# A change to a kernel

A Trainium2 kernel in raw Bass. Each change is traced through the code before it is run; then its result is given, and at the end why.

## The inputs

The reference program's inputs, by name, type and shape:

~~~text
L0_attn_x: float32 [16, 256, 256]
L0_attn_W_in: float32 [9248, 256]
L0_attn_conv_w: float32 [512, 1, 4]
L0_attn_conv_b: float32 [512]
L0_attn_A_log: float32 [32]
L0_attn_D_param: float32 [512]
L0_attn_dt_bias: float32 [32]
L0_attn_W_out: float32 [256, 512]
L0_ffn_gate_w: float32 [8, 256]
L0_ffn_w_up: float32 [704, 256]
L0_ffn_w_gate: float32 [704, 256]
L0_ffn_w_down: float32 [256, 704]
L0_ffn_up_A: float32 [8, 16, 256]
L0_ffn_up_B: float32 [8, 704, 16]
L0_ffn_gate_A: float32 [8, 16, 256]
L0_ffn_gate_B: float32 [8, 704, 16]
L0_ffn_down_A: float32 [8, 16, 704]
L0_ffn_down_B: float32 [8, 256, 16]
~~~

## The kernel

This version passes the check below. Parts that the changes do not touch are left out, as marked.

~~~python
import math
from contextlib import ExitStack
import concourse.bass as bass
from concourse import mybir
F32 = mybir.dt.float32
F32R = mybir.dt.float32r
ACT = mybir.ActivationFunctionType
ALU = mybir.AluOpType
AX_X = mybir.AxisListType.X
P = 128
SEQS, SEQ, DM = 16, 256, 256
TOK = SEQS * SEQ
TILES = TOK // P
KT = DM // P
H, HD, N = 32, 16, 128
DI = H * HD
CT = DI // P
TAPS = 4
GH = 4
GROUPS = H // GH
GCH = GH * HD
CPS = SEQ // P
BLK = 512
NBLK = TOK // BLK
TPB = BLK // P
E, R = 8, 16
# ... lines 27 to 32 left out
def f32(ap):
    return ap.bitcast(F32)
class Scope:
    over = []
    def __init__(self, nc, ctx, stage):
        self.nc, self.ctx, self.stage = nc, ctx, stage
    def sb(self, name, shape, dt=F32):
        return self.ctx.enter_context(self.nc.sbuf_tensor(f"{self.stage}_{name}", shape, dt))
    def bank(self, name):
        return self.ctx.enter_context(self.nc.psum_tensor(f"{self.stage}_{name}", [P, 512], F32))
    def sem(self, name):
        made = self.nc.alloc_semaphore(f"{self.stage}_{name}")
        self.over.append(made)
        return made
def three_passes(pe, out, wh, wl, xh, xl, start, stop, skip=False):
    pe.matmul(out, wh, xh, start=start, stop=False, skip_group_check=skip)
    pe.matmul(out, wh, xl, start=False, stop=False, skip_group_check=skip)
    return pe.matmul(out, wl, xh, start=False, stop=stop, skip_group_check=skip)
def at_least(eng, sem, value):
    if not isinstance(value, int) or value > 0:
        eng.wait_ge(sem, value)
# ... lines 54 to 68 left out
def stage_load_and_moments(nc, d, keep):
    with ExitStack() as ctx:
        sc = Scope(nc, ctx, "ln1")
        x_sb, mean, rstd = keep["x"], keep["mean"], keep["rstd"]
        st = sc.sb("st", [P, TILES, 6])
        al = slice(None)
        weights = Weights(sc, "w", [("val", keep["wv_h"], keep["wv_l"],
                                     [((al, al, slice(0, DI)), d["w_val"]),
                                      ((al, al, slice(DI, DI + 2 * H)), d["w_dt"])])])
        x_in = [sc.sem(f"x_in{c}") for c in range(8)]
# ... lines 79 to 104 left out
def stage_values(nc, d, keep):
    with ExitStack() as ctx:
        sc = Scope(nc, ctx, "val")
        x_sb, mean, rstd, xh, xl, dt_raw = (keep[n] for n in ("x", "mean", "rstd", "xh", "xl", "dt"))
        w_h, w_l = keep["wv_h"], keep["wv_l"]
# ... lines 110 to 121 left out
        small_in, pad_ready = sc.sem("small_in"), sc.sem("pad_ready")
# ... lines 123 to 143 left out
        def live(n):
            return not isinstance(n, int) or 0 <= n < SEQS
# ... lines 146 to 185 left out
        def _(pe):
            pe.wait_ge(small_in, 64)
            def slot(s, k):
# ... lines 189 to 197 left out
                if live(n):
                    pe.wait_ge(xlo_done, n + 1)
                    cols = bass.ds(n * SEQ, SEQ)
# ... lines 201 to 225 left out
        def _(act):
            act.wait_ge(pad_ready, 2)
            act.wait_ge(small_in, 64)
            def slot(s, k):
# ... lines 230 to 235 left out
                if live(n):
# ... lines 237 to 240 left out
                    for b in range(2):
# ... lines 242 to 244 left out
                        for ct in (2 * b, 2 * b + 1):
                            last = act.activation(acc[j][:, ct, :], ps_v[b][:, (ct % 2) * SEQ:(ct % 2 + 1) * SEQ],
                                                  ACT.Identity, bias=conv_b[:, ct:ct + 1],
                                                  scale=taps[:, ct, TAPS - 1:TAPS])
# ... lines 249 to 259 left out
                if live(m - 1):
                    o, kk = m - 1, 1 - k
# ... lines 262 to 266 left out
        def _(v):
# ... lines 268 to 274 left out
            def slot(s, k):
                n = s - 1
                if starts(s):
                    v.wait_ge(xhi_done, s + 1)
                    cols = bass.ds(s * SEQ, SEQ)
# ... lines 280 to 293 left out
                if live(s - 3):
                    o, kk = s - 3, 1 - k
# ... lines 296 to 301 left out
def stage_decay(nc, d, keep):
    with ExitStack() as ctx:
        sc = Scope(nc, ctx, "dec")
        dt, cumT = keep["dt"], keep["cumT"]
        az, ex, cum, carry = (sc.sb(n, [2 * H, TOK // 2]) for n in ("az", "ex", "cum", "carry"))
        a_log, na, ident = sc.sb("a_log", [2 * H, 1]), sc.sb("na", [2 * H, 1]), sc.sb("ident", [2 * H, 2 * H])
        ps = [sc.bank(f"ps{b}") for b in range(2)]
        small_in, ones, carry_ready, a_exp, na_done = (
            sc.sem(n) for n in ("small_in", "ones", "carry_ready", "a_exp", "na_done"))
        az_done, ex_done, ln_done, sp_done, ld_done, cum_done, tr_done, cumT_done, cum_out = (
            sc.sem(n) for n in ("az_done", "ex_done", "ln_done", "sp_done", "ld_done", "cum_done",
                                "tr_done", "cumT_done", "cum_out"))
        CH = 4
        W = TOK // 2 // CH
        HALF = TOK // 4 // P
        part = [slice(c * W, (c + 1) * W) for c in range(CH)]
        block = ctx.enter_context(nc.Block())
        @block.sync
        def _(sp):
            sp.dma_start(a_log[:], d["a_log"]).then_inc(small_in, 16)
            sp.dma_start(ident[:], d["ident"][0:2 * H, 0:2 * H]).then_inc(small_in, 16)
            by_parity = d["cum"].rearrange("h (s two l) -> two h s l", two=2, l=SEQ)
            pairs = W // SEQ
# ... lines 325 to 339 left out
        def _(act):
            for c in range(CH):
                act.wait_ge(az_done, c + 1)
                act.activation(ex[:, part[c]], az[:, part[c]], ACT.Exp).then_inc(ex_done, 1)
            act.wait_ge(small_in, 32)
            act.activation(na[:], a_log[:], ACT.Exp).then_inc(a_exp, 1)
            for c in range(CH):
                act.wait_ge(ex_done, c + 1)
                act.activation(ex[:, part[c]], ex[:, part[c]], ACT.Ln, bias=1.0).then_inc(ln_done, 1)
            act.wait_ge(na_done, 1)
            for c in range(CH):
                act.wait_ge(sp_done, c + 1)
                act.activation(dt[:, part[c]], dt[:, part[c]], ACT.Copy, scale=na[:, 0:1]).then_inc(ld_done, 1)
        @block.vector
        def _(v):
            for c in range(CH):
                v.scalar_tensor_tensor(az[:, part[c]], dt[:, part[c]], -1.0, dt[:, part[c]],
                                       ALU.mult, ALU.min).then_inc(az_done, 1)
            v.wait_ge(a_exp, 1)
            v.tensor_scalar(na[:], na[:], -1.0, None, ALU.mult).then_inc(na_done, 1)
            v.wait_ge(carry_ready, 1)
            for c in range(CH + 1):
                if c < CH:
                    v.wait_ge(ln_done, c + 1)
                    v.scalar_tensor_tensor(dt[:, part[c]], dt[:, part[c]], 0.0, ex[:, part[c]],
                                           ALU.max, ALU.add).then_inc(sp_done, 1)
                if c >= 1:
                    v.wait_ge(ld_done, c)
                    v.tensor_tensor_scan(cum[:, part[c - 1]], carry[:, part[c - 1]], dt[:, part[c - 1]], 0.0,
                                         ALU.mult, ALU.add).then_inc(cum_done, 1)
# ... lines 370 to 379 stand in the diff
            for b in range(2):
                for t in range(HALF):
                    col = (b * HALF + t) * P
                    if col % W == 0:
                        pe.wait_ge(cum_done, col // W + 1)
                    last = pe.transpose(ps[b][:, t * 2 * H:(t + 1) * 2 * H], cum[:, col:col + P], ident[:])
                last.then_inc(tr_done, 1)
# ... lines 387 to 497 stand in the diff
                pool.memset(f32(vp[k][:]), 0.0).then_inc(zeroed, 1)
            weights.zero(pool)
# ... lines 500 to 663 stand in the diff
        self.items = items
        self.raws = [sc.sb(f"{name}_{label}", list(hi.shape)) for label, hi, _, _ in items]
        self.loaded = [sc.sem(f"{name}_{label}_loaded") for label, _, _, _ in items]
        self.zeroed, self.hi_done, self.lo_done = (
            sc.sem(f"{name}_{n}") for n in ("zeroed", "hi_done", "lo_done"))
    def zero(self, pool):
        for raw in self.raws:
            pool.memset(raw[:], 0.0).then_inc(self.zeroed, 1)
    def load(self, sp):
        for i, (_, _, _, loads) in enumerate(self.items):
            sp.wait_ge(self.zeroed, i + 1)
            for where, src in loads:
                sp.dma_start(self.raws[i][where], src).then_inc(self.loaded[i], 16)
    def split_hi(self, act, first=0, end=None):
        for i, (_, hi, _, loads) in list(enumerate(self.items))[first:end]:
            act.wait_ge(self.loaded[i], 16 * len(loads))
            act.activation(hi[:], self.raws[i][:], ACT.Copy).then_inc(self.hi_done, 1)
    def split_lo(self, eng):
        for i, (_, hi, lo, _) in enumerate(self.items):
            eng.wait_ge(self.hi_done, i + 1)
            eng.tensor_tensor(lo[:], self.raws[i][:], f32(hi[:]), ALU.subtract).then_inc(self.lo_done, 1)
def stage_mixer_out(nc, d, keep):
    with ExitStack() as ctx:
        sc = Scope(nc, ctx, "out")
        x_sb, mean, rstd, xh, xl = (keep[n] for n in ("x", "mean", "rstd", "xh", "xl"))
        wg_h, wg_l = keep["wg_h"], keep["wg_l"]
        wo_h, wo_l = (sc.sb(n, [P, CT, DM], F32R) for n in ("wo_h", "wo_l"))
        every = (slice(None), slice(None), slice(None))
        weights = Weights(sc, "w", [("out", wo_h, wo_l, [(every, d["w_out"])])])
        st = sc.sb("st", [P, TILES, 6])
        yb = [sc.sb(f"yb{k}", [P, CT, BLK]) for k in range(2)]
        sg = [sc.sb(f"sg{ct}", [P, BLK]) for ct in range(CT)]
        u_h = [sc.sb(f"u_h{k}", [P, CT, BLK], F32R) for k in range(2)]
        u_l = [sc.sb(f"u_l{k}", [P, CT, BLK], F32R) for k in range(2)]
# ... lines 698 to 703 stand in the diff
            sc.sem(n) for n in ("o_done", "x_done", "stats_done", "step", "var_ready", "root_done",
                                "rstd_done", "x_out"))
        block = ctx.enter_context(nc.Block())
        def slots(eng, slot):
            for n in range(2):
                slot(n, n % 2)
            with eng.Fori(1, NBLK // 2) as q:
                for k in range(2):
                    slot(q * 2 + k, k)
            for n in range(NBLK, NBLK + 2):
                slot(n, n % 2)
        def live(n):
            return not isinstance(n, int) or 0 <= n < NBLK
        @block.sync
# ... lines 718 to 723 stand in the diff
                    for half in range(2):
                        rows = slice(half * GCH, (half + 1) * GCH)
# ... lines 726 to 731 stand in the diff
                                 x_sb[:, bass.ds((n - 2) * TPB, TPB), :]).then_inc(x_out, 16)
            slots(sp, slot)
            sp.wait_ge(x_out, 16 * NBLK)
        @block.tensor
        def _(pe):
            def slot(n, k):
                m = n - 1
                if live(n):
                    for ct in range(CT):
                        at_least(pe, sg_done, CT * (n - 1) + ct + 1)
                        for kt in range(KT):
                            last = three_passes(pe, ps_g[ct][:], wg_h[:, kt, ct * P:(ct + 1) * P],
# ... lines 744 to 747 left out
                if live(m):
                    if isinstance(n, int) and n == 1:
                        pe.wait_ge(weights.lo_done, 1)
# ... lines 751 to 762 left out
        def _(act):
            weights.split_hi(act)
            def slot(n, k):
                if live(n):
# ... lines 767 to 770 left out
                    for ct in range(CT):
                        act.wait_ge(u_done, CT * n + ct + 1)
                        at_least(act, o_done, 2 * (n - 1))
                        act.activation(u_h[k][:, ct, :], yb[k][:, ct, :], ACT.Copy).then_inc(uh_done, 1)
            slots(act, slot)
            act.wait_ge(var_ready, 1)
            act.activation(rstd[:], rstd[:], ACT.Sqrt).then_inc(root_done, 1)
        @block.gpsimd
        def _(pool):
            weights.zero(pool)
            def slot(n, k):
                if live(n):
                    pool.wait_ge(y_in[k], 64 * (n - k) + 128)
                    for ct in range(CT):
                        pool.wait_ge(sg_done, CT * n + ct + 1)
                        pool.tensor_tensor(yb[k][:, ct, :], yb[k][:, ct, :], sg[ct][:], ALU.mult
                                           ).then_inc(u_done, 1)
            slots(pool, slot)
        @block.vector
        def _(v):
            weights.split_lo(v)
            def slot(n, k):
                m = n - 1
                if live(n):
                    for ct in range(CT):
                        v.wait_ge(uh_done, CT * n + ct + 1)
# ... lines 797 to 802 stand in the diff
                        v.tensor_tensor(x_sb[:, two, :], ps_o[b][:].rearrange("p (q d) -> p q d", q=2),
                                        x_sb[:, two, :], ALU.add).then_inc(x_done, 1)
                    for q in range(TPB):
                        v.wait_ge(x_done, 2 * m + q // 2 + 1)
                        one = bass.ds(m * TPB + q, 1)
                        v.bn_stats(st[:, one, :].rearrange("p o s -> p (o s)"),
                                   x_sb[:, one, :].rearrange("p o d -> p (o d)")).then_inc(stats_done, 1)
            slots(v, slot)
            finish_moments(v, st, mean, rstd, stats_done, step, var_ready, root_done, rstd_done)
def stage_route(nc, d, keep, expert_weights):
    with ExitStack() as ctx:
        sc = Scope(nc, ctx, "rt")
        x_sb, mean, rstd = keep["x"], keep["mean"], keep["rstd"]
        wr_h, wr_l = (sc.sb(n, [P, KT, P], F32R) for n in ("wr_h", "wr_l"))
        weights = Weights(sc, "w", [("route", wr_h, wr_l, [((slice(None), slice(None), slice(0, E)), d["w_route"])])]
# ... lines 818 to 836 left out
        small_in = sc.sem("small_in")
        xn_ready, tr_done, hi_done, lo_done, l_done, lT_done, lt_done, lg_done = (
            sc.sem(n) for n in ("xn_ready", "tr_done", "hi_done", "lo_done", "l_done", "lT_done",
                                "lt_done", "lg_done"))
        x2_out = [sc.sem(f"x2_out{k}") for k in range(2)]
        step, top_done, topT_done, mx_done, soft_exp, soft_done, hotT_done, hot_copied, out = (
            sc.sem(n) for n in ("step", "top_done", "topT_done", "mx_done", "soft_exp", "soft_done",
                                "hotT_done", "hot_copied", "out"))
        block = ctx.enter_context(nc.Block())
        def slots(eng, slot, side=None):
# ... lines 847 to 859 left out
        def live(n):
            return not isinstance(n, int) or 0 <= n < NBLK
        @block.sync
        def _(sp):
            sp.dma_start(ident[:], d["ident"]).then_inc(small_in, 16)
            sp.dma_start(rank[:], d["rank"]).then_inc(small_in, 16)
# ... lines 866 to 1017 left out
        for part, place in (("h", xh), ("l", xl)):
# ... lines 1019 to 1038 left out
def stage_experts(nc, d, w):
    with ExitStack() as ctx:
        sc = Scope(nc, ctx, "ffn")
# ... lines 1042 to 1065 left out
        x2_in, msk_in, w_in, x1_in, out_done = (
# ... lines 1067 to 1080 left out
        def walk(eng, step):
            def blocks(n, k):
                for h in range(HT):
                    step(n, h, k)
            for n in range(2):
                blocks(n, n % 2)
            with eng.Fori(1, NBLK // 2 - 1) as q:
                for k in range(2):
                    blocks(q * 2 + k, k)
            for n in range(NBLK - 2, NBLK + 1):
                blocks(n, n % 2)
        def live(n, end):
            return not isinstance(n, int) or 0 <= n < end
        @block.sync
        def _(sp):
            def load(n, k):
                cols = bass.ds(n * BLK, BLK)
                at_least(sp, ug0_done, HT * (n - 1))
                for dst, src in ((x2h, "x2h"), (x2l, "x2l")):
                    sp.dma_start(f32(dst[k][:]), d[src][bass.ds(n, 1)].rearrange("n p k l -> p (n k) l")
                                 ).then_inc(x2_in[k], 16)
                at_least(sp, zp_done, 2 * (n - 1))
                for r in range(2):
                    sp.dma_start(msk[k][:, r, :], d["hot"][r * E:(r + 1) * E, cols].unsqueeze(1)
                                 .broadcast_to([E, R, BLK])).then_inc(msk_in[k], 16)
                at_least(sp, chf_done, 2 * HT * (n - 1))
                sp.dma_start(wbc[k][:], d["soft"][:, cols].partition_broadcast(P)).then_inc(w_in[k], 16)
            def store(n, k):
                for b in range(2):
                    sp.wait_ge(fin_evac, 2 * n + b + 1)
                    sp.dma_start(d["out"][bass.ds(n * 2 + b, 1)].rearrange("s (c p) d -> p (s c) d", p=P),
                                 xo[k][:, 2 * b:2 * b + 2, :]).then_inc(out_done[k], 16)
# ... lines 1113 to 1133 left out
        def _(pe):
# ... lines 1135 to 1155 left out
            def step(n, h, k):
# ... lines 1157 to 1177 left out
                if live(c - 1, STEPS):
                    hh = (h - 1) % HT
                    nn, kk = (n, k) if h >= 1 else (n - 1, 1 - k)
# ... lines 1181 to 1239 left out
        def _(pool):
# ... lines 1241 to 1245 left out
            def step(n, h, k):
# ... lines 1247 to 1252 left out
                if live(c - 1, STEPS):
                    j = (h - 1) % 2
                    kk = k if h >= 1 else 1 - k
# ... lines 1256 to 1269 left out
        def _(v):
            def masked_ax(n, k, parts):
                for a in parts:
                    b = a % 2
                    mask = msk[k][:, 0, :] if a < 2 else mdif[:]
# ... lines 1275 to 1282 left out
            def step(n, h, k):
# ... lines 1284 to 1290 left out
                if h == 2 and live(n - 1, NBLK):
                    m, kk = n - 1, 1 - k
# ... lines 1293 to 1297 left out
                if h == 4 and live(n - 1, NBLK):
                    m, kk = n - 1, 1 - k
                    v.wait_ge(x1_in[kk], 8 * (m - kk) + 16)
                    for b in range(2):
                        v.wait_ge(fin_done, 2 * m + b + 1)
                        two = xo[kk][:, 2 * b:2 * b + 2, :]
# ... lines 1304 to 1311 left out
                if h == 3 and live(n - 1, NBLK):
                    v.wait_ge(zh_done, n)
                    v.tensor_tensor(z_l[:], z_f[0][:], f32(z_h[:]), ALU.subtract).then_inc(zl_done, 1)
# ... lines 1315 to 1319 left out
                if live(c, STEPS):
                    v.wait_ge(s0_done, c + 1)
                    v.tensor_tensor(ch_f[0][j][:], ps_g[j][:], ch_f[0][j][:], ALU.mult).then_inc(p0_done, 1)
                if live(c - 1, STEPS):
                    v.wait_ge(s1_done, c)
                    v.tensor_tensor(ch_f[1][1 - j][:], ps_g[1 - j][:], ch_f[1][1 - j][:], ALU.mult
                                    ).then_inc(p1_done, 1)
            v.wait_ge(msk_in[0], 32)
            masked_ax(0, 0, (0, 1))
            walk(v, step)
def program(nc, d):
    before = len(Scope.over)
    with ExitStack() as whole:
        sm = Scope(nc, whole, "m")
# ... lines 1334 to 1345 stand in the diff
                    for n in ("wv_h", "wv_l"):
                        keep[n] = se.sb(n, [P, KT, DI + P], F32R)
                    stage_load_and_moments(nc, d, keep)
                    stage_values(nc, d, keep)
# ... lines 1350 to 1359 stand in the diff
def kernel(**inputs):
    import numpy as np
    import concourse.bacc as bacc
    from concourse.bass_utils import run_bass_kernel_spmd
    a = {n[3:]: np.asarray(v) for n, v in inputs.items()}
    w = a["attn_W_in"]
    bc = w[2 * DI:2 * DI + 2 * H * N].reshape(2, H, N, KT, P)
    def by_k(m):
        return np.ascontiguousarray(m.T.reshape(-1, P, m.shape[0]).transpose(1, 0, 2))
    arrays = {
        "x": a["attn_x"],
        "w_val": by_k(w[:DI]),
# ... lines 1372 to 1406 left out
~~~

## The check

Each version is built for the chip and then run in the instruction-level simulator with its race detector on. The run must end, and the outputs must be finite and agree with the reference within bounds. A version can fail by a data race, a semaphore race, a deadlock, NaN or inf, wrong values, a read of memory that it has not written, or a refusal by the build. The simulator fills memory that was never written with NaN and refuses most reads of bytes that still belong to an earlier tile.

## Change 1, to the kernel above

~~~diff
--- before.py
+++ after.py
@@ -370,10 +370,10 @@
             for b in range(2):
                 v.wait_ge(tr_done, b + 1)
                 for c in range(CPS):
-                    v.tensor_copy(cumT[:, b * 16:(b + 1) * 16, :].rearrange(
-                                      "p (s two c) h -> p s two c h", two=2, c=CPS)[:, :, :, c, :],
-                                  ps[b][:].rearrange("p (s c two h) -> p s c two h", c=CPS, two=2, h=H)[:, :, c, :, :]
-                                  ).then_inc(cumT_done, 1)
+                    v.tensor_scalar(cumT[:, b * 16:(b + 1) * 16, :].rearrange(
+                                        "p (s two c) h -> p s two c h", two=2, c=CPS)[:, :, :, c, :],
+                                    ps[b][:].rearrange("p (s c two h) -> p s c two h", c=CPS, two=2, h=H)[:, :, c, :, :],
+                                    -1.0, None, ALU.mult).then_inc(cumT_done, 1)
         @block.tensor
         def _(pe):
             pe.wait_ge(small_in, 32)
@@ -387,111 +387,87 @@
 def stage_mixer(nc, d, keep):
     with ExitStack() as ctx:
         sc = Scope(nc, ctx, "mix")
-        xh, xl, cumT = (keep[n] for n in ("xh", "xl", "cumT"))
+        xh, xl, ncumT = (keep[n] for n in ("xh", "xl", "cumT"))
         mask = sc.sb("mask", [P, P])
         weights = Weights(sc, "gate", [("w", keep["wg_h"], keep["wg_l"],
                                         [((slice(None), slice(None), slice(None)), d["w_gate"])])])
         w_raw = [sc.sb(f"w_raw{j}", [P, KT, 2 * N]) for j in range(GH)]
         w_h = [sc.sb(f"w_h{j}", [P, KT, 2 * N], F32R) for j in range(GH)]
         w_l = [sc.sb(f"w_l{j}", [P, KT, 2 * N], F32R) for j in range(GH)]
-        cum = [sc.sb(f"cum{k}", [P, GH, SEQ]) for k in range(2)]
-        vst = [sc.sb(f"vst{k}", [P, CPS, GCH]) for k in range(2)]
-        vp = [sc.sb(f"vp{k}", [P, CPS, GH, 2, GCH], F32R) for k in range(2)]
+        cum = [sc.sb(f"cum{k}", [P, GH, BLK]) for k in range(3)]
+        vst = [sc.sb(f"vst{k}", [P, TPB, GCH]) for k in range(2)]
+        vp = [sc.sb(f"vp{k}", [P, TPB, GH, 2, GCH], F32R) for k in range(2)]
         d_param = sc.sb("d_param", [GCH, GROUPS])
-        vT = [sc.sb(f"vT{k}", [GCH, SEQ]) for k in range(2)]
-        dv = [sc.sb(f"dv{k}", [GCH, SEQ]) for k in range(2)]
-        y_lo = sc.sb("y_lo", [GCH, SEQ])
+        vT = [sc.sb(f"vT{k}", [GCH, BLK]) for k in range(2)]
+        yst = [sc.sb(f"yst{k}", [GCH, BLK]) for k in range(2)]
         LW = SEQ + P
-        dec = [sc.sb(f"dec{k}", [P, GH, LW]) for k in range(2)]
-        hl = [sc.sb(f"hl{k}", [P, P]) for k in range(2)]
-        bc = [sc.sb(f"bc{k}", [P, 2, 2 * SEQ], F32R) for k in range(2)]
-        m_f = [sc.sb(f"m_f{k}", [P, LW]) for k in range(2)]
-        m_h = [sc.sb(f"m_h{k}", [P, LW], F32R) for k in range(4)]
-        m_l = [sc.sb(f"m_l{k}", [P, LW], F32R) for k in range(4)]
-        yst = [sc.sb(f"yst{k}", [GCH, SEQ]) for k in range(2)]
-        ps_p = [sc.bank(f"ps_p{k}") for k in range(4)]
-        ps_c = [sc.bank(f"ps_c{k}") for k in range(2)]
+        dec = [sc.sb(f"dec{k}", [P, 2, LW]) for k in range(3)]
+        bc = [sc.sb(f"bc{k}", [P, 2, 2, BLK], F32R) for k in range(2)]
+        m_h = [sc.sb(f"m_h{k}", [P, 2, LW], F32R) for k in range(2)]
+        m_l = [sc.sb(f"m_l{k}", [P, 2, LW], F32R) for k in range(2)]
+        ps_p = [ctx.enter_context(nc.psum_tensor(f"mix_ps_p{k}", [P, 2, BLK], F32)) for k in range(2)]
+        ps_c = ctx.enter_context(nc.psum_tensor("mix_ps_c", [P, 2, BLK], F32))
         ps_y = [sc.bank(f"ps_y{k}") for k in range(2)]
         small_in, zeroed = sc.sem("small_in"), sc.sem("zeroed")
+        w_in = [sc.sem(f"w_in{j}") for j in range(GH)]
+        cum_in = [sc.sem(f"cum_in{k}") for k in range(3)]
+        v_in = [sc.sem(f"v_in{k}") for k in range(2)]
         vT_in = [sc.sem(f"vT_in{k}") for k in range(2)]
-        dv_done, ylo_done, yhi_done = sc.sem("dv_done"), sc.sem("ylo_done"), sc.sem("yhi_done")
-        w_in = [sc.sem(f"w_in{j}") for j in range(GH)]
-        cum_in = [sc.sem(f"cum_in{k}") for k in range(2)]
-        v_in = [sc.sem(f"v_in{k}") for k in range(2)]
         y_out = [sc.sem(f"y_out{k}") for k in range(2)]
-        w_hi, w_lo, hl_done, own_done = (sc.sem(n) for n in ("w_hi", "w_lo", "hl_done", "own_done"))
-        dif_done, msk_done, vh_done, vp_done = (
-            sc.sem(n) for n in ("dif_done", "msk_done", "vh_done", "vp_done"))
-        p_done, bh_done, bl_done, c_done, exp_done = (
-            sc.sem(n) for n in ("p_done", "bh_done", "bl_done", "c_done", "exp_done"))
-        mt_done, mh_done, ml_done, pv_done, y_evac = (
-            sc.sem(n) for n in ("mt_done", "mh_done", "ml_done", "pv_done", "y_evac"))
-        ITERS = GROUPS * SEQS
+        w_hi, w_lo = sc.sem("w_hi"), sc.sem("w_lo")
+        dif_done, msk_done, exp_done, vh_done, vp_done = (
+            sc.sem(n) for n in ("dif_done", "msk_done", "exp_done", "vh_done", "vp_done"))
+        p_done, bh_done, bl_done, c_done = (sc.sem(n) for n in ("p_done", "bh_done", "bl_done", "c_done"))
+        mt_done, mh_done, ml_done, pv_done, yl_done, y_evac = (
+            sc.sem(n) for n in ("mt_done", "mh_done", "ml_done", "pv_done", "yl_done", "y_evac"))
+        ITERS = GROUPS * NBLK
         UNITS = GH * ITERS
         block = ctx.enter_context(nc.Block())
-        def walk(eng, iteration, after_first=None, last=None):
-            pairs = SEQS // 2 - (1 if last else 0)
-            def end_of_group(g):
-                if last:
-                    s = SEQS - 2
-                    iteration(g * SEQS + s, g, s, 0)
-                    last(g * SEQS + s + 1, g, s + 1, 1)
-            for i in range(4):
-                if after_first and i == 2:
-                    after_first(0)
-                iteration(i, 0, i, i % 2)
-            with eng.Fori(2, pairs) as q:
-                for k in range(2):
-                    iteration(q * 2 + k, 0, q * 2 + k, k)
-            end_of_group(0)
-            with eng.Fori(1, GROUPS) as g:
-                if after_first:
-                    for k in range(2):
-                        iteration(g * SEQS + k, g, k, k)
-                    after_first(g)
-                with eng.Fori(1 if after_first else 0, pairs) as q:
-                    for k in range(2):
-                        s = q * 2 + k
-                        iteration(g * SEQS + s, g, s, k)
-                end_of_group(g)
-            for i in range(ITERS, ITERS + 4):
-                iteration(i, GROUPS - 1, i, i % 2)
-        def live(n, end):
-            return not isinstance(n, int) or 0 <= n < end
+        def place(t):
+            i = t // GH
+            return i, i // NBLK, i % NBLK, t % GH
         @block.sync
         def _(sp):
             def load_weights(g):
                 for j in range(GH):
-                    at_least(sp, w_lo, g * GH + j - GH + 1)
-                    sp.dma_start(w_raw[j][:], d["w_bc"][bass.ds((g % GROUPS) * GH + j, 1)].rearrange("h p k n -> p (h k) n")
-                                 ).then_inc(w_in[j], 16)
-            def iteration(i, g, s, k):
-                if live(i, ITERS):
-                    at_least(sp, msk_done, i - 1)
-                    sp.dma_start(cum[k][:], d["cum"][bass.ds(g * GH, GH), bass.ds(s * SEQ, SEQ)]
-                                 .partition_broadcast(P)).then_inc(cum_in[k], 16)
-                    at_least(sp, vp_done, i - 1)
-                    sp.dma_start(vst[k][:], d["val"][bass.ds(s, 1), :, :, bass.ds(g * GCH, GCH)]
-                                 .rearrange("s p c q -> p (s c) q")).then_inc(v_in[k], 16)
-                    at_least(sp, dv_done, i - 1)
-                    sp.dma_start(vT[k][:], d["vT"][bass.ds(g * GCH, GCH), bass.ds(s * SEQ, SEQ)]
-                                 ).then_inc(vT_in[k], 16)
-                if live(i - 3, ITERS):
-                    sp.wait_ge(y_evac, i - 2)
-                    sp.dma_start(d["y"][bass.ds(i - 3, 1)].rearrange("i c l -> (i c) l"), yst[1 - k][:]
-                                 ).then_inc(y_out[1 - k], 16)
-            def next_weights(g):
-                load_weights(g + 1)
-                if isinstance(g, int):
-                    weights.load(sp)
+                    at_least(sp, w_lo, (g - 1) * GH + j + 1)
+                    sp.dma_start(w_raw[j][:], d["w_bc"][g * GH + j]).then_inc(w_in[j], 16)
+            def load(i):
+                g, q, k = i // NBLK, i % NBLK, i % 2
+                at_least(sp, dif_done, GH * (i - 2))
+                sp.dma_start(cum[i % 3][:], d["cum"][g * GH:(g + 1) * GH, q * BLK:(q + 1) * BLK]
+                             .partition_broadcast(P)).then_inc(cum_in[i % 3], 16)
+                at_least(sp, vp_done, i - 1)
+                for s in range(2):
+                    sp.dma_start(vst[k][:, CPS * s:CPS * (s + 1), :],
+                                 d["val"][2 * q + s, :, :, g * GCH:(g + 1) * GCH]).then_inc(v_in[k], 16)
+            def load_vT(i):
+                g, q, k = i // NBLK, i % NBLK, i % 2
+                at_least(sp, yl_done, i - 1)
+                sp.dma_start(vT[k][:], d["vT"][g * GCH:(g + 1) * GCH, q * BLK:(q + 1) * BLK]
+                             ).then_inc(vT_in[k], 16)
+            def store(i):
+                g, q, k = i // NBLK, i % NBLK, i % 2
+                first = g * SEQS + 2 * q
+                sp.wait_ge(y_evac, i + 1)
+                sp.dma_start(d["y"][first:first + 2].rearrange("s c l -> c s l"),
+                             yst[k][:].rearrange("c (s l) -> c s l", s=2)).then_inc(y_out[k], 16)
             load_weights(0)
             sp.dma_start(mask[:], d["mask"]).then_inc(small_in, 16)
             sp.dma_start(d_param[:], d["d_param"]).then_inc(small_in, 16)
-            walk(sp, iteration, next_weights)
+            for i in range(ITERS + 3):
+                if i < ITERS:
+                    load(i)
+                if 1 <= i <= ITERS:
+                    load_vT(i - 1)
+                if i % NBLK == 2 and i // NBLK + 1 < GROUPS:
+                    load_weights(i // NBLK + 1)
+                if i == NBLK:
+                    weights.load(sp)
+                if i >= 3:
+                    store(i - 3)
             for k in range(2):
                 sp.wait_ge(y_out[k], 16 * (ITERS // 2))
-            for j in range(GH):
-                sp.wait_ge(w_in[j], 16 * (GROUPS + 1))
         @block.gpsimd
         def _(pool):
             for k in range(2):
@@ -500,164 +476,152 @@
             pool.wait_ge(zeroed, 2)
             pool.wait_ge(small_in, 32)
             def diag(k, part):
-                return bass.AP(vp[k], part * GCH, [[CPS * GH * P, P], [GH * P, CPS], [P + HD, GH], [1, HD]])
-            def iteration(i, g, s, k):
-                if live(i, ITERS):
-                    pool.wait_ge(cum_in[k], 8 * (i - k) + 16)
-                    at_least(pool, mt_done, GH * (i - 1))
+                return bass.AP(vp[k], part * GCH, [[TPB * GH * P, P], [GH * P, TPB], [P + HD, GH], [1, HD]])
+            for t in range(UNITS):
+                i, g, q, j = place(t)
+                k = i % 2
+                if j == 0:
+                    pool.wait_ge(cum_in[i % 3], 16 * (i // 3 + 1))
+                at_least(pool, mt_done, t - 2)
+                for s in range(2):
                     for c in range(CPS):
-                        row = cumT[:, bass.ds(s * CPS + c, 1), bass.ds(g * GH, GH)].rearrange("p o h -> p (o h)")
-                        w = SEQ if c == 0 else P
-                        pool.tensor_tensor(dec[k][:, :, c * SEQ:c * SEQ + w], cum[k][:, :, c * P:c * P + w],
-                                           row.unsqueeze(2).broadcast_to([P, GH, w]), ALU.subtract
-                                           ).then_inc(dif_done, 1)
-                    pool.wait_ge(dif_done, 2 * i + 2)
-                    pool.wait_ge(v_in[k], 8 * (i - k) + 16)
+                        tile = (2 * q + s) * CPS + c
+                        w = SEQ - c * P
+                        last = pool.tensor_scalar(
+                            dec[t % 3][:, s, c * SEQ:c * SEQ + w], cum[i % 3][:, j, s * SEQ + c * P:(s + 1) * SEQ],
+                            ncumT[:, tile, g * GH + j:g * GH + j + 1], 1.0, ALU.add, ALU.mult)
+                last.then_inc(dif_done, 1)
+                pool.wait_ge(dif_done, t + 1)
+                tri = dec[t % 3][:].rearrange("p s (b l) -> p s b l", l=P)[:, :, 0:3:2, :]
+                pool.tensor_tensor(tri, tri, mask[:].unsqueeze(1).unsqueeze(1).broadcast_to([P, 2, 2, P]),
+                                   ALU.add).then_inc(msk_done, 1)
+                if j == 0:
+                    pool.wait_ge(v_in[k], 32 * (i // 2 + 1))
                     at_least(pool, pv_done, GH * (i - 1))
-                    tri = dec[k][:].rearrange("p h (b l) -> p h b l", l=P)[:, :, 0:3:2, :]
-                    pool.tensor_tensor(tri, tri, mask[:].unsqueeze(1).unsqueeze(1).broadcast_to([P, GH, 2, P]),
-                                       ALU.add).then_inc(msk_done, 1)
                     v4 = vst[k][:].rearrange("p c (h q) -> p c h q", q=HD)
                     pool.tensor_copy(diag(k, 0), v4).then_inc(vh_done, 1)
                     pool.wait_ge(vh_done, i + 1)
                     pool.tensor_tensor(diag(k, 1), v4, diag(k, 0).bitcast(F32), ALU.subtract
                                        ).then_inc(vp_done, 1)
-            walk(pool, iteration)
         @block.tensor
         def _(pe):
             pe.wait_ge(zeroed, 2)
-            def iteration(i, g, s, k):
-                cols = None
-                for j in range(GH):
-                    t = i * GH + j
-                    if live(i, ITERS):
-                        pe.wait_ge(w_lo, g * GH + j + 1)
-                        at_least(pe, bl_done, t - 3)
-                        cols = bass.ds(s * SEQ, SEQ)
-                        for b in range(2):
-                            for kt in range(KT):
-                                last = three_passes(
-                                    pe, ps_p[j][:, b * SEQ:(b + 1) * SEQ],
-                                    w_h[j][:, kt, b * N:(b + 1) * N], w_l[j][:, kt, b * N:(b + 1) * N],
-                                    xh[:, kt, cols], xl[:, kt, cols], kt == 0, kt == KT - 1)
-                        last.then_inc(p_done, 1)
-                    if live(t - 2, UNITS):
-                        pe.wait_ge(bl_done, t - 1)
-                        at_least(pe, mt_done, t - 3)
-                        hi, lo = bc[j % 2][:, 0, :], bc[j % 2][:, 1, :]
-                        three_passes(pe, ps_c[j % 2][:, 0:SEQ], hi[:, 0:P], lo[:, 0:P],
-                                     hi[:, SEQ:], lo[:, SEQ:], True, True)
-                        pe.matmul(ps_c[j % 2][:, SEQ:], hi[:, P:SEQ], bc[j % 2][:, :, SEQ + P:],
-                                  start=True, stop=False, skip_group_check=True)
-                        pe.matmul(ps_c[j % 2][:, SEQ:LW], lo[:, P:SEQ], hi[:, SEQ + P:],
-                                  start=False, stop=True, skip_group_check=True).then_inc(c_done, 1)
-                    if live(t - 4, UNITS):
-                        n, o = i - 1, 1 - k
-                        if j == 0:
-                            pe.wait_ge(vp_done, n + 1)
-                            at_least(pe, y_evac, n - 1)
-                        pe.wait_ge(ml_done, t - 3)
-                        for c in range(CPS):
-                            seen = slice(c * P, SEQ)
-                            mine = slice(c * SEQ, c * SEQ + SEQ - c * P)
-                            pe.matmul(ps_y[o][:, seen], vp[o][:, c, j, :, :].rearrange("p h q -> p (h q)"),
-                                      m_h[j][:, mine], start=(j == 0 and c == 0), stop=False,
-                                      skip_group_check=True)
-                            last = pe.matmul(ps_y[o][0:GCH, seen], vp[o][:, c, j, 0, :], m_l[j][:, mine],
-                                             start=False, stop=(j == GH - 1 and c == CPS - 1),
-                                             skip_group_check=True)
-                        last.then_inc(pv_done, 1)
-            walk(pe, iteration)
+            def project(t):
+                i, g, q, j = place(t)
+                if q == 0:
+                    pe.wait_ge(w_lo, g * GH + j + 1)
+                cols = slice(q * BLK, (q + 1) * BLK)
+                for b in range(2):
+                    for kt in range(KT):
+                        last = three_passes(pe, ps_p[t % 2][:, b, :], w_h[j][:, kt, b * N:(b + 1) * N],
+                                            w_l[j][:, kt, b * N:(b + 1) * N], xh[:, kt, cols], xl[:, kt, cols],
+                                            kt == 0, kt == KT - 1)
+                last.then_inc(p_done, 1)
+            def scores(t):
+                pe.wait_ge(bl_done, t + 1)
+                at_least(pe, ml_done, t)
+                for s in range(2):
+                    for c in range(CPS):
+                        own = slice(s * SEQ + c * P, s * SEQ + (c + 1) * P)
+                        seen = slice(s * SEQ + c * P, (s + 1) * SEQ)
+                        hi, lo = bc[t % 2][:, 0, :, :], bc[t % 2][:, 1, :, :]
+                        last = three_passes(pe, ps_c[:, s, c * SEQ:c * SEQ + SEQ - c * P], hi[:, 0, own], lo[:, 0, own],
+                                            hi[:, 1, seen], lo[:, 1, seen], True, True)
+                last.then_inc(c_done, 1)
+            def values(t):
+                i, g, q, j = place(t)
+                o = i % 2
+                if j == 0:
+                    pe.wait_ge(vp_done, i + 1)
+                    at_least(pe, y_evac, i - 1)
+                for s in range(2):
+                    for c in range(CPS):
+                        seen = slice(s * SEQ + c * P, (s + 1) * SEQ)
+                        mine = slice(c * SEQ, c * SEQ + SEQ - c * P)
+                        pe.matmul(ps_y[o][:, seen], vp[o][:, s * CPS + c, j, :, :].rearrange("p h q -> p (h q)"),
+                                  m_h[t % 2][:, s, mine], start=(j == 0 and s == 0 and c == 0), stop=False,
+                                  skip_group_check=True)
+                        last = pe.matmul(ps_y[o][0:GCH, seen], vp[o][:, s * CPS + c, j, 0, :], m_l[t % 2][:, s, mine],
+                                         start=False, stop=(j == GH - 1 and s == 1 and c == CPS - 1),
+                                         skip_group_check=True)
+                last.then_inc(pv_done, 1)
+            for t in range(UNITS + 3):
+                if t < UNITS:
+                    project(t)
+                if t == UNITS + 1:
+                    pe.wait_ge(ml_done, UNITS - 1)
+                if t == UNITS + 2:
+                    pe.wait_ge(ml_done, UNITS)
+                if t >= 3:
+                    values(t - 3)
+                if 1 <= t <= UNITS:
+                    scores(t - 1)
         @block.scalar
         def _(act):
             act.wait_ge(small_in, 32)
             def split_weights(g, j):
                 act.wait_ge(w_in[j], g * 16 + 16)
                 act.activation(w_h[j][:], w_raw[j][:], ACT.Copy).then_inc(w_hi, 1)
-            def last(i, g, s, k):
-                iteration(i, g, s, k, True)
-            def iteration(i, g, s, k, last=False):
-                if live(i - 2, ITERS):
-                    act.wait_ge(pv_done, GH * (i - 1))
-                    at_least(act, y_evac, i - 2)
-                    act.activation(y_lo[:], ps_y[k][GCH:, 0:SEQ], ACT.Copy).then_inc(ylo_done, 1)
-                for j in range(GH):
-                    t = i * GH + j
-                    if live(t - 3, UNITS):
-                        r = (j + 1) % 4
-                        act.wait_ge(mt_done, t - 2)
-                        at_least(act, pv_done, t - 6)
-                        act.activation(m_h[r][:], m_f[(j + 1) % 2][:], ACT.Copy).then_inc(mh_done, 1)
-                    if live(t - 2, UNITS):
-                        act.wait_ge(c_done, t - 1)
-                        at_least(act, own_done, t - 3)
-                        act.activation(hl[j % 2][:], ps_c[j % 2][:, LW:], ACT.Copy).then_inc(hl_done, 1)
-                    if live(i, ITERS):
-                        act.wait_ge(p_done, t + 1)
-                        at_least(act, c_done, t - 1)
-                        if j == 3:
-                            act.wait_ge(vT_in[k], 8 * (i - k) + 16)
-                            at_least(act, yhi_done, i - 1)
-                        act.activation(bc[j % 2][:, 0, :], ps_p[j][:], ACT.Copy).then_inc(bh_done, 1)
-                        if j < 2:
-                            act.wait_ge(msk_done, i + 1)
-                            half = dec[k][:, 2 * j:2 * j + 2, :]
-                            act.activation(half, half, ACT.Exp).then_inc(exp_done, 1)
-                        if last:
-                            split_weights(g + 1, j)
-                        if j == 3:
-                            act.activation(dv[k][:], vT[k][:], ACT.Copy, scale=d_param[:, bass.ds(g, 1)]
-                                           ).then_inc(dv_done, 1)
             for j in range(GH):
                 split_weights(0, j)
-            walk(act, iteration, last=last)
+            for t in range(UNITS + 1):
+                if t < UNITS:
+                    i, g, q, j = place(t)
+                    act.wait_ge(p_done, t + 1)
+                    at_least(act, c_done, t - 1)
+                    act.activation(bc[t % 2][:, 0, :, :], ps_p[t % 2][:], ACT.Copy).then_inc(bh_done, 1)
+                    act.wait_ge(msk_done, t + 1)
+                    act.activation(dec[t % 3][:], dec[t % 3][:], ACT.Exp).then_inc(exp_done, 1)
+                    if q == NBLK - 1 and g + 1 < GROUPS:
+                        split_weights(g + 1, j)
+                if t >= 1:
+                    act.wait_ge(mt_done, t)
+                    at_least(act, pv_done, t - 2)
+                    act.activation(m_h[(t - 1) % 2][:], ps_c[:, :, 0:LW], ACT.Copy).then_inc(mh_done, 1)
             weights.split_hi(act)
         @block.vector
         def _(v):
             def split_weights(g, j):
                 v.wait_ge(w_hi, g * GH + j + 1)
                 v.tensor_tensor(w_l[j][:], w_raw[j][:], f32(w_h[j][:]), ALU.subtract).then_inc(w_lo, 1)
-            def last(i, g, s, k):
-                iteration(i, g, s, k, True)
-            def iteration(i, g, s, k, last=False):
-                for j in range(GH):
-                    t = i * GH + j
-                    if j == 1 and live(i - 2, ITERS):
-                        v.wait_ge(pv_done, GH * (i - 1))
-                        v.wait_ge(dv_done, i - 1)
-                        at_least(v, y_out[k], 8 * (i - k) - 16)
-                        v.tensor_tensor(yst[k][:], ps_y[k][0:GCH, 0:SEQ], dv[k][:], ALU.add).then_inc(yhi_done, 1)
-                    if j == 2 and live(i - 2, ITERS):
-                        v.wait_ge(ylo_done, i - 1)
-                        v.wait_ge(yhi_done, i - 1)
-                        v.tensor_tensor(yst[k][:], yst[k][:], y_lo[:], ALU.add).then_inc(y_evac, 1)
-                    if live(t - 3, UNITS):
-                        r = (j + 1) % 4
-                        v.wait_ge(mh_done, t - 2)
-                        at_least(v, pv_done, t - 6)
-                        v.tensor_tensor(m_l[r][:], m_f[(j + 1) % 2][:], f32(m_h[r][:]), ALU.subtract
-                                        ).then_inc(ml_done, 1)
-                    if live(t - 2, UNITS):
-                        r = (j + 2) % 4
-                        kk = k if j >= 2 else 1 - k
-                        n = i if j >= 2 else i - 1
-                        v.wait_ge(c_done, t - 1)
-                        v.wait_ge(hl_done, t - 1)
-                        own = ps_c[j % 2][:, SEQ:LW]
-                        v.tensor_tensor(own, own, hl[j % 2][:], ALU.add).then_inc(own_done, 1)
-                        v.wait_ge(own_done, t - 1)
-                        v.wait_ge(exp_done, n * 2 + r // 2 + 1)
-                        v.tensor_tensor(m_f[j % 2][:], ps_c[j % 2][:, 0:LW], dec[kk][:, r, :], ALU.mult
-                                        ).then_inc(mt_done, 1)
-                    if live(i, ITERS):
-                        v.wait_ge(bh_done, t + 1)
-                        v.tensor_tensor(bc[j % 2][:, 1, :], ps_p[j][:], f32(bc[j % 2][:, 0, :]), ALU.subtract
-                                        ).then_inc(bl_done, 1)
-                        if last:
-                            split_weights(g + 1, j)
+            def evacuate(i):
+                g, k = i // NBLK, i % 2
+                v.wait_ge(pv_done, GH * (i + 1))
+                v.wait_ge(vT_in[k], 16 * (i // 2 + 1))
+                at_least(v, y_out[k], 16 * (i // 2))
+                v.scalar_tensor_tensor(yst[k][:], vT[k][:], d_param[:, g:g + 1], ps_y[k][GCH:, :], ALU.mult, ALU.add
+                                       ).then_inc(yl_done, 1)
+            def evacuate_high(i):
+                k = i % 2
+                v.wait_ge(yl_done, i + 1)
+                v.tensor_tensor(yst[k][:], ps_y[k][0:GCH, :], yst[k][:], ALU.add).then_inc(y_evac, 1)
+            v.wait_ge(small_in, 32)
             for j in range(GH):
                 split_weights(0, j)
-            walk(v, iteration, last=last)
+            for t in range(UNITS + 1):
+                if t >= 1:
+                    v.wait_ge(c_done, t)
+                    v.wait_ge(exp_done, t)
+                    v.tensor_tensor(ps_c[:, :, 0:LW], ps_c[:, :, 0:LW], dec[(t - 1) % 3][:], ALU.mult
+                                    ).then_inc(mt_done, 1)
+                if t < UNITS:
+                    i, g, q, j = place(t)
+                    v.wait_ge(bh_done, t + 1)
+                    v.tensor_tensor(bc[t % 2][:, 1, :, :], ps_p[t % 2][:], f32(bc[t % 2][:, 0, :, :]), ALU.subtract
+                                    ).then_inc(bl_done, 1)
+                    if q == NBLK - 1 and g + 1 < GROUPS:
+                        split_weights(g + 1, j)
+                if t >= 1:
+                    v.wait_ge(mh_done, t)
+                    at_least(v, pv_done, t - 2)
+                    v.tensor_tensor(m_l[(t - 1) % 2][:], ps_c[:, :, 0:LW], f32(m_h[(t - 1) % 2][:]), ALU.subtract
+                                    ).then_inc(ml_done, 1)
+                if t % GH == 3 and t >= 2 * GH - 1:
+                    evacuate(t // GH - 1)
+                if t % GH == 0 and t >= 2 * GH:
+                    evacuate_high(t // GH - 2)
+            evacuate(ITERS - 1)
+            evacuate_high(ITERS - 1)
             weights.split_lo(v)
 class Weights:
     def __init__(self, sc, name, items):
@@ -698,6 +662,7 @@
         ps_g = [sc.bank(f"ps_g{ct}") for ct in range(CT)]
         ps_o = [sc.bank(f"ps_o{b}") for b in range(2)]
         y_in = [sc.sem(f"y_in{k}") for k in range(2)]
+        x_in = [sc.sem(f"x_in{k}") for k in range(2)]
         g_done, sg_done, u_done, uh_done, ul_done = (
             sc.sem(n) for n in ("g_done", "sg_done", "u_done", "uh_done", "ul_done"))
         o_done, x_done, stats_done, step, var_ready, root_done, rstd_done, x_out = (
@@ -718,6 +683,7 @@
         def _(sp):
             weights.load(sp)
             y_view = d["y"].rearrange("(c f s) r l -> f r c s l", c=CT, f=2)
+            x_view = d["x"].rearrange("s (c p) d -> p (s c) d", p=P)
             def slot(n, k):
                 if live(n):
                     at_least(sp, ul_done, CT * (n - 1))
@@ -726,6 +692,8 @@
                         for ct in range(CT):
                             sp.dma_start(yb[k][rows, ct, :].rearrange("p (s l) -> p s l", l=SEQ),
                                          y_view[half, :, ct, bass.ds(n * 2, 2), :]).then_inc(y_in[k], 16)
+                    sp.dma_start(x_sb[:, bass.ds(n * TPB, TPB), :], x_view[:, bass.ds(n * TPB, TPB), :]
+                                 ).then_inc(x_in[k], 16)
                 if live(n - 2):
                     sp.wait_ge(x_done, 2 * (n - 1))
                     sp.dma_start(d["x1"][:, bass.ds((n - 2) * TPB, TPB), :],
@@ -797,6 +765,7 @@
                         v.tensor_tensor(u_l[k][:, ct, :], yb[k][:, ct, :], f32(u_h[k][:, ct, :]), ALU.subtract
                                         ).then_inc(ul_done, 1)
                 if live(m):
+                    v.wait_ge(x_in[1 - k], 8 * (m - (1 - k)) + 16)
                     for b in range(2):
                         v.wait_ge(o_done, 2 * m + b + 1)
                         two = bass.ds(m * TPB + 2 * b, 2)
@@ -1334,12 +1303,14 @@
         keep = {"xh": sm.sb("xh", [P, KT, TOK], F32R), "xl": sm.sb("xl", [P, KT, TOK], F32R)}
         with ExitStack() as ctx:
             sc = Scope(nc, ctx, "k")
-            keep.update(x=sc.sb("x", [P, TILES, DM]), mean=sc.sb("mean", [P, TILES]),
-                        rstd=sc.sb("rstd", [P, TILES]))
+            keep.update(mean=sc.sb("mean", [P, TILES]), rstd=sc.sb("rstd", [P, TILES]))
+            for n in ("wg_h", "wg_l"):
+                keep[n] = sc.sb(n, [P, KT, DI], F32R)
             with ExitStack() as mix:
                 keep["cumT"] = Scope(nc, mix, "c").sb("cumT", [P, TILES, H])
                 with ExitStack() as early:
                     se = Scope(nc, early, "e")
+                    keep["x"] = se.sb("x", [P, TILES, DM])
                     keep["dt"] = se.sb("dt", [2 * H, TOK // 2])
                     keep["vs"] = [se.sb(f"vs{k}", [P, CT, SEQ]) for k in range(2)]
                     keep["vtok"] = [se.sb(f"vtok{k}", [P, CPS, DI]) for k in range(2)]
@@ -1350,10 +1321,9 @@
                     stage_decay(nc, d, keep)
                 nc.clear_and_free_semaphores(Scope.over[before:])
                 nc.all_engine_barrier()
-                for n in ("wg_h", "wg_l"):
-                    keep[n] = Scope(nc, mix, "g").sb(n, [P, KT, DI], F32R)
                 stage_mixer(nc, d, keep)
-                stage_mixer_out(nc, d, keep)
+            keep["x"] = sc.sb("x1", [P, TILES, DM])
+            stage_mixer_out(nc, d, keep)
             w, items = expert_weights(keep["xh"], keep["xl"], d)
             stage_route(nc, d, keep, items)
         stage_experts(nc, d, w)
~~~

### Trace

1. Hunks in order.
- Decay: the copy into `cumT` becomes `tensor_scalar` by -1.0, so `cumT` holds negated sums.
- Mixer: rewritten around 512-token blocks. ITERS = 64, UNITS = 256. `cum` and `dec` have three slots, `bc`, `m_h`, `m_l`, `vst`, `vp`, `vT` and `yst` two. PSUM is `ps_p` 2×2 banks, `ps_c` 2, `ps_y` 2.
- Mixer out: new `x_in[k]`, a reload of `x` into `x_sb`, and a wait before the residual add.
- Program: `x` moves to the early scope, `wg_h` and `wg_l` to the longer one, and a fresh `x1` tile serves as `keep["x"]`.

2. Space and banks. Banks: 4 + 2 + 2 = 8, which fits. SBUF per partition in the mixer: `xh` and `xl` 65536, moments 256, `wg` 8192, `cumT` 4096, mixer tiles 118304 (`cum` 24576, weights 24576 + 4096, `vp` 16384, `bc` 16384, `dec` 9216, the rest 23072). The sum is 196384, below the roughly 208 KiB the Trainium skill gives as usable. Mixer out comes to about 177152. The values and route totals cannot be formed, because their tiles are left out.

3. Operands. `ncumT[:, tile, g*GH+j : +1]` is [128,1]. `cum + (-cumT)` equals the former difference. The pieces have w = 256 and 128, filling 384 = LW. `tri` picks blocks 0 and 2, the two diagonal blocks. `diag` uses partition step 4·4·128 = 2048 and tile step 512, matching `vp`'s shape. The `evacuate` instruction has one PSUM tensor, `ps_y[k][GCH:, :]`, and SBUF operands that all start at partition 0, so no two SBUF inputs differ in quadrant. `evacuate_high` also has one PSUM input. GpSimd touches only SBUF.

4. Does `project(t)` overwrite `ps_p[t % 2]` before unit t-2 is read? At PE trip t-1, `scores(t-2)` runs `pe.wait_ge(bl_done, t - 1)`, so the Vector read of t-2 is over, and that read itself followed `bh_done`. Trip 2 is covered by `bl_done >= 1`.

5. Does `values(t-3)` read `m_h`/`m_l` without a wait? `scores(t-2)` in the preceding trip waited for `ml_done >= t-2`, covering unit t-3. At trip 256, unit 253 is covered by `scores(254)`. Units 254 and 255 have the explicit waits for 255 and 256.

6. `ps_c` is single. `scores(t)` waits `ml_done >= t`, so the last Vector read of unit t-1 is finished. Within a unit the chain is `c_done`, `mt_done`, `mh_done`, `ml_done`, so ScalarE and VectorE never meet there. Two groups share a bank, but the c = 0 group ends before the c = 1 start clears the bits.

7. `ps_y` accumulation. The only start is at j = s = c = 0, on all 128 rows, clearing the whole bank. Columns 256:512 for s = 1 then find clear bits and are overwritten. The m_l pass adds on rows 0:64. Reuse waits `y_evac >= i-1`, which means block i-2 is evacuated.

8. Slot reuse elsewhere. `dec[t % 3]`: Pool waits `mt_done >= t-2`, so unit t-3 has been consumed. `bc[t % 2]`: ScalarE waits `c_done >= t-1`. `m_h` and `m_l`: `pv_done >= t-2`. `vp`: `pv_done >= 4(i-1)`. Weights: the group change follows `p_done >= t+1` on ScalarE, and VectorE follows `w_hi`. Each write is behind its final reader.

9. Can the mixer stop? Trip t of VectorE needs `scores(t-1)`, issued in PE trip t, which needs VectorE trip t-1. `evacuate(i)` runs at VectorE trip 4i+7 and needs `values(4i+3)`, in PE trip 4i+6. SP at i = 3 needs `y_evac >= 1`, given at VectorE trip 8, for which cum blocks 0 to 2 are already requested. The tail evacuates block 63 after trip 256. No cycle appears.

10. Mixer DMA semaphores. `cum[i % 3]` load i waits `dif_done >= 4(i-2)`, so block i-3's load was waited on before load i issues on the same semaphore. `v_in[k]`: `vp_done >= i-1` implies load i-2 was seen. `vT_in[k]`: `yl_done >= i-1` likewise. `y_out[k]`: store i follows `y_evac >= i+1`, whose evacuation waited for store i-2. The removed final `w_in` waits belonged to an extra load that is gone. Each of these semaphores has one generation in flight.

11. Mixer out, the same question for `x_in`. SP slot n does `at_least(sp, ul_done, CT * (n - 1))`, issues eight y loads, then the x load with `.then_inc(x_in[k], 16)`. The wait `v.wait_ge(x_in[1 - k], 8 * (m - (1 - k)) + 16)` sits in `live(m)` with m = n-1, after the `ul_done` increments of slot n.
- Slot 0: SP issues x load 0 on `x_in[0]`. Slot 1: x load 1 on `x_in[1]`.
- VectorE slot 0 produces `ul_done` = 4 without ever looking at `x_in`.
- SP slot 2 needs `ul_done >= 4`, then issues x load 2, again on `x_in[0]`.
- VectorE waits `x_in[0] >= 16` only in slot 1.

12. Does anything else force x load 0 to finish before x load 2 is issued? `ul_done` comes through `uh_done`, `u_done` and `y_in[0] >= 128`, which cover only the y loads. The `x_done` wait for block 0 in SP slot 2 stands after the load. `x_done >= 2` is therefore not yet required. No other printed wait names `x_in[0]`.

13. Does the shared SP queue close it? The Trainium skill's DMA page says completion is not FIFO per issuing engine, and that two DMAs in flight on one semaphore can fill a wait's count before the earlier one has landed. If the wait could be reached before load 0 has landed, part of load 0's 16 increments plus part of load 2's could meet `>= 16`. In the middle, m = 2 waits for 32 while load 4 may be issued after `ul_done >= 12`, again before that wait. The end has the same form: load 7 can overlap load 5. Only the final wait of each parity, 64, demands all four loads.

14. Remaining program changes. `x1` is allocated after the mixer scope closes and is loaded for all eight blocks before the adds. The destinations are disjoint, so the reload overwrites no updated block. `d["x"]` in `s (c p) d` order gives the 32 tiles. Whether the early code changed `x` in place lies in left-out lines.

15. Weighing. The mixer's riskiest new reuse, single `ps_c`, is closed by `at_least(pe, ml_done, t)`. The fault is the `x_in` wait, met at block 0 of mixer out: load 2 may be in flight on the semaphore that the wait for load 0 reads. The missing order between load 0 and the issue of load 2 is there on every schedule, though actual timing would often hide it. A semaphore race is forecast; the doubt is whether the detector treats same-queue DMAs as ordered.

Verdict before the run: it fails with a semaphore race (chance of passing: 24 in 100).

### Result

The version passed the check. It also gave the right result on a Trainium2 chip.

## Why change 1 passed

A near version read memory that it had not written, or went out of bounds:

~~~text
RuntimeError: Attempt to read data for sbuf tensor k_x1 (id: 76) accessed memory that's potentially conflicting with
  - c_cumT (line 40, 
~~~

From that version to this one:

~~~diff
--- before.py
+++ after.py
@@ -663,4 +663,5 @@
         ps_o = [sc.bank(f"ps_o{b}") for b in range(2)]
         y_in = [sc.sem(f"y_in{k}") for k in range(2)]
+        x_in = [sc.sem(f"x_in{k}") for k in range(2)]
         g_done, sg_done, u_done, uh_done, ul_done = (
             sc.sem(n) for n in ("g_done", "sg_done", "u_done", "uh_done", "ul_done"))
@@ -683,4 +684,5 @@
             weights.load(sp)
             y_view = d["y"].rearrange("(c f s) r l -> f r c s l", c=CT, f=2)
+            x_view = d["x"].rearrange("s (c p) d -> p (s c) d", p=P)
             def slot(n, k):
                 if live(n):
@@ -691,4 +693,6 @@
                             sp.dma_start(yb[k][rows, ct, :].rearrange("p (s l) -> p s l", l=SEQ),
                                          y_view[half, :, ct, bass.ds(n * 2, 2), :]).then_inc(y_in[k], 16)
+                    sp.dma_start(x_sb[:, bass.ds(n * TPB, TPB), :], x_view[:, bass.ds(n * TPB, TPB), :]
+                                 ).then_inc(x_in[k], 16)
                 if live(n - 2):
                     sp.wait_ge(x_done, 2 * (n - 1))
@@ -762,4 +766,5 @@
                                         ).then_inc(ul_done, 1)
                 if live(m):
+                    v.wait_ge(x_in[1 - k], 8 * (m - (1 - k)) + 16)
                     for b in range(2):
                         v.wait_ge(o_done, 2 * m + b + 1)
@@ -1300,4 +1305,6 @@
             sc = Scope(nc, ctx, "k")
             keep.update(mean=sc.sb("mean", [P, TILES]), rstd=sc.sb("rstd", [P, TILES]))
+            for n in ("wg_h", "wg_l"):
+                keep[n] = sc.sb(n, [P, KT, DI], F32R)
             with ExitStack() as mix:
                 keep["cumT"] = Scope(nc, mix, "c").sb("cumT", [P, TILES, H])
@@ -1315,6 +1322,4 @@
                 nc.clear_and_free_semaphores(Scope.over[before:])
                 nc.all_engine_barrier()
-                for n in ("wg_h", "wg_l"):
-                    keep[n] = Scope(nc, mix, "g").sb(n, [P, KT, DI], F32R)
                 stage_mixer(nc, d, keep)
             keep["x"] = sc.sb("x1", [P, TILES, DM])
~~~

The riskiest place is the new tile `keep["x"] = sc.sb("x1", [P, TILES, DM])`. It is allocated after the `mix` scope closes, so it may take bytes of that scope, `cumT` among them. The residual add reads it through `x_sb`.

The deciding rule comes from the message and the check: bytes that still belong to an earlier tile may as a rule not be read before the new tile writes them.

The near version also had `x1`, but no reload. Its message names a read of `k_x1` conflicting with `c_cumT`. The residual `v.tensor_tensor` is likely the reader, since the message is cut off.

Here `sp.dma_start(x_sb[:, bass.ds(n * TPB, TPB), :], x_view[...])` writes every block, and `v.wait_ge(x_in[1 - k], 8 * (m - (1 - k)) + 16)` precedes its add. The wait is 16 for blocks 0 and 1, 32 for block 2 and 64 for block 7. Each semaphore receives four loads, 64 in all.

The near version also allocated `wg_h` and `wg_l` in `mix`, although `stage_mixer_out` reads them after that scope closes. Allocating them under `sc` removes that second hazard, which the printed part of the message does not name.

The two loads that can share `x_in[0]` were not reported, and the chip result was right. The detector's rule for such loads is not printed.

The trace in hindsight. Step 15 went wrong. Steps 11 and 12 read the order correctly: SP slot 2 needs only `ul_done >= 4`, so no semaphore wait proves x load 0 complete before load 2 is issued on `x_in[0]`. Step 13's rule is also the skill page's.

Step 15 took it as likely that the checker would report this, with only its doubt about same-queue DMAs against it. Step 13 did not weigh what VectorE has already waited for when it reaches the `x_in` wait, and step 15 said only that timing would often hide it. Both loads go through SP, and load 2 waits for block 0's gate work through `ul_done`. For `>= 16` to pass early, one SDMA engine must finish its share of load 2 while another still owes load 0. But VectorE reaches that wait only after `uh_done >= 8`, which follows `u_done` and `y_in[1] >= 128`, and those y loads, 64 rows on all 16 engines, were queued on SP behind x load 0. By the page each engine's increment lands only after that engine's earlier writes, so load 0 has landed by then: it is an order, not a margin.

Step 14 reached the real protection, the reload of all eight blocks, but did not name `cumT` as a possible former owner of those bytes. The recounted sums in step 2 hold.

To carry over. When a tile is moved to a fresh allocation after a scope closes, check that every block of it is written, and waited for, before its first read, and that other tiles still read there outlive the scope. Two loads in flight on one semaphore are a hazard by the skill page, but not by themselves proof that this check fails.
